# A change to a kernel

A Trainium2 kernel in raw Bass. Each change is traced through the code before it is run; then its result is given, and at the end why.

## The inputs

From the reference program:

~~~python
kernel_name = 'mk_vit_tower_d1_tok_img1024_r4_7aa954'
~~~

The reference program's inputs, by name, type and shape:

~~~text
x: float32 [64, 96, 96, 3]
L0_tok_W: float32 [768, 256]
L0_attn_latent_w: float32 [256, 72]
L0_attn_latent_b: float32 [72]
L0_attn_Wd_w: float32 [16, 256, 72]
L0_attn_Wd_b: float32 [16, 72]
L0_attn_out_w: float32 [1152, 256]
L0_attn_out_b: float32 [256]
L0_ffn_w_gate: float32 [1024, 256]
L0_ffn_w_up: float32 [1024, 256]
L0_ffn_w_down: float32 [256, 1024]
~~~

## The kernel

This version passes the check below. Parts that the changes do not touch are left out, as marked.

~~~python
from contextlib import ExitStack
import concourse.bass as bass
from concourse import mybir
ALU = mybir.AluOpType
ACT = mybir.ActivationFunctionType
AX = mybir.AxisListType
F32 = mybir.dt.float32
F32R = mybir.dt.float32r
F16 = mybir.dt.float16
BF16 = mybir.dt.bfloat16
I32 = mybir.dt.int32
P = 128
# ... lines 13 to 19 left out
C = 256
KC = C // P
H, L = 16, 72
I = 1024
# ... lines 24 to 29 left out
G = 8
# ... lines 31 to 34 left out
NJ = TOK // T8
REST = TOK - NJ * T8
PAIRS = G // 2
# ... lines 38 to 44 left out
def vit_tower(nc, x, consts, tok_w, lat_w, lat_b, wd_w, wd_b, out_w, out_b, w_gate, w_up, w_down, out):
    x_rows = x.rearrange("b (g p) w c -> (b g) (p w c)", p=PATCH)
    out_rows = out.rearrange("b (g w) c -> (b g) w c", w=GRID)
    with ExitStack() as whole:
        def sb(name, shape, dt, stack=whole):
            return stack.enter_context(nc.sbuf_tensor(name, shape, dt))
        def sem(name):
            return whole.enter_context(nc.semaphore(name))
        ps = whole.enter_context(nc.psum_tensor("ps", [P, 8, 512], F32))
# ... lines 54 to 57 left out
        h = sb("h", [P, TILES, C], F32)
# ... lines 59 to 65 left out
        ow_hi = sb("ow_hi", [P, LC, C], F16)
        ow_lo = sb("ow_lo", [P, LC, C], F16)
        wgT = sb("wgT", [P, KC, I], BF16)
        wuT = sb("wuT", [P, KC, I], BF16)
        wdT = sb("wdT", [P, NI, C], BF16)
# ... lines 71 to 79 left out
        ow = z[:, :, 0:C]
# ... lines 81 to 84 left out
        with ExitStack() as one:
# ... lines 86 to 89 left out
            tokw = sb("tokw", [P, FC, C], F32, one)
            tokw_hi = sb("tokw_hi", [P, FC, C], F32R, one)
            tokw_lo = sb("tokw_lo", [P, FC, C], F32R, one)
# ... lines 93 to 100 left out
            mv = sb("mv", [P, 2, 2], F32, one)
            std = sb("std", [P, 2], F32, one)
            rstd = sb("rstd", [P, 2], F32, one)
            xn = sb("xn", [P, 2, C], F32, one)
# ... lines 105 to 150 left out
            def since(t, n):
                return not isinstance(t, int) or t >= n
            def column(xnT, k, w):
                if isinstance(w, int) and w == 0:
                    k, w = k - 1, GRID
                view = xnT[:, :, k * P * GRID:(k + 1) * P * GRID].rearrange("p c (t w) -> p c t w", w=GRID)
                return view[:, :, :, bass.ds(w - 1, 1)].rearrange("p c t o -> p c (t o)")
# ... lines 158 to 167 left out
            def _(pool):
                for t in range(TILES):
# ... lines 170 to 173 left out
                    pool.tensor_scalar(xo[:, t % 2, :].rearrange("p (a r) -> p a r", r=RUN), xr[:, k % 2, :, w, :],
                                       1.0, None, ALU.mult).then_inc(x_ordered, 1)
            @block.scalar
            def _(act):
# ... lines 178 to 184 left out
                with nc.allow_non_contiguous_dma(reason="bias vectors"):
# ... lines 186 to 195 left out
                def step(k, w, u, has_last, has_tile, has_next):
# ... lines 197 to 199 left out
                    if has_tile:
                        act.wait_ge(embedded, t + 1)
                        nc.scalar.copy(h[:, bass.ds(BLOCKS * w + k, 1), :], ps[:, 4 + u:5 + u, 0:C]).then_inc(h_kept, 1)
                        act.wait_ge(mv_done, t + 1)
                        nc.scalar.activation(std[:, u:u + 1], mv[:, u, 1:2], ACT.Sqrt, bias=eps[:, 0:1]).then_inc(std_done, 1)
                    if has_last:
                        act.wait_ge(xn_transposed, t)
                        nc.scalar.copy(column(xnT_hi, k, w), ps[:, 7 - u, 0:C].rearrange("p (k t) -> p k t", k=KC)).then_inc(xn_hi, 1)
                act.wait_ge(memsets, 2)
                def weights(part):
# ... lines 210 to 213 left out
                    nc.scalar.activation(wq_hi[:, kc].rearrange("p c l h -> p (c l) h"), wd[:, kc].rearrange("p h m -> p m h"),
                                         ACT.Identity, scale=shrink[:, 0:1]).then_inc(w_hi_done, 1)
                    if kc == KC - 1:
                        nc.scalar.activation(lat_hi[:, :, :], lat[:, :, :], ACT.Identity, scale=shrink[:, 1:2]).then_inc(w_hi_done, 1)
                tower(act, lambda: x_high(0, 0), step, weights)
            @block.vector
            def _(dve):
# ... lines 221 to 228 left out
                dve.tensor_tensor(tokw_lo[:, :, :], tokw[:, :, :], tokw_hi[:, :, :].bitcast(F32), ALU.subtract).then_inc(tokw_split, 1)
                def x_low(t, u):
                    dve.wait_ge(x_hi, t + 1)
                    dve.tensor_tensor(xT_lo[:, u, :, :].rearrange("p (a c) t -> p a (c t)", a=2), ps[:, 2 * u:2 * u + 2, 0:3 * P],
                                      xT_hi[:, u, :, :].bitcast(F32).rearrange("p (a c) t -> p a (c t)", a=2), ALU.subtract).then_inc(x_split, 1)
                def step(k, w, u, has_last, has_tile, has_next):
# ... lines 235 to 237 left out
                    if has_tile:
                        tile = h[:, bass.ds(BLOCKS * w + k, 1), :].rearrange("p o c -> p (o c)")
# ... lines 240 to 244 left out
                        dve.bn_aggr(mv[:, u, :], stats[:, u, :]).then_inc(mv_done, 1)
                        dve.wait_ge(std_done, t + 1)
                        dve.reciprocal(rstd[:, u:u + 1], std[:, u:u + 1]).then_inc(rstd_done, 1)
# ... lines 248 to 250 left out
                        dve.tensor_scalar(xn[:, u, :], tile, mv[:, u, 0:1],
                                          rstd[:, u:u + 1], ALU.subtract, ALU.mult).then_inc(normed, 1)
                    if has_last:
                        dve.wait_ge(xn_hi, t)
                        dve.tensor_tensor(column(xnT_lo, k, w), ps[:, 7 - u, 0:C].rearrange("p (k t) -> p k t", k=KC),
                                          column(xnT_hi, k, w), ALU.subtract).then_inc(xn_split, 1)
                def ranges(part):
# ... lines 258 to 269 left out
                    dve.scalar_tensor_tensor(out=most[:, 0:2], in0=bias_most[:, :], scalar=1.0 / 16, in1=most[:, 0:2],
                                             op0=ALU.mult, op1=ALU.max).then_inc(prep, 1)
                    dve.wait_ge(most_turned, 1)
                    dve.tensor_reduce(most3[:, 0:1], ps[0:3, 7, C:C + P], AX.X, ALU.max).then_inc(prep, 1)
# ... lines 274 to 278 left out
                    dve.tensor_scalar(pow_diag[:, :], ident[0:3, 0:3], pow3[:, 0:1], None, ALU.mult).then_inc(prep, 1)
                    dve.wait_ge(pow_spread, 1)
                    dve.tensor_copy(grow[:, :], ps[:, 7, C + P:C + P + 3]).then_inc(prep, 1)
                    dve.wait_ge(prep, 13)
                    dve.reciprocal(shrink[:, :], grow[:, :]).then_inc(prep, 1)
                    dve.scalar_tensor_tensor(out=exp_scale[:, :], in0=grow[:, 0:1], scalar=0.25, in1=grow[:, 1:2],
                                             op0=ALU.mult, op1=ALU.mult).then_inc(prep, 1)
                    dve.tensor_tensor(out_scale[:, :], grow[:, 1:2], grow[:, 2:3], ALU.mult).then_inc(prep, 1)
                    dve.wait_ge(prep, 16)
                    dve.tensor_scalar(qbias[:, :], qbias[:, :], shrink[:, 0:1], None, ALU.mult).then_inc(prep, 1)
                    dve.tensor_scalar(kbias[:, :], kbias[:, :], shrink[0:L, 1:2], None, ALU.mult).then_inc(prep, 1)
                def weights(part):
# ... lines 291 to 295 left out
                    dve.scalar_tensor_tensor(out=wq_lo[:, kc].rearrange("p c l h -> p (c l) h"), in0=wd[:, kc].rearrange("p h m -> p m h"),
                                             scalar=shrink[:, 0:1], in1=wq_hi[:, kc].rearrange("p c l h -> p (c l) h"),
                                             op0=ALU.mult, op1=ALU.subtract).then_inc(w_split, 1)
                    if kc == KC - 1:
                        dve.wait_ge(w_hi_done, KC + 1)
                        dve.scalar_tensor_tensor(out=lat_lo[:, :, :], in0=lat[:, :, :], scalar=shrink[:, 1:2], in1=lat_hi[:, :, :],
                                                 op0=ALU.mult, op1=ALU.subtract).then_inc(w_split, 1)
# ... lines 303 to 305 left out
            def _(pe):
# ... lines 307 to 313 left out
                def step(k, w, u, has_last, has_tile, has_next):
# ... lines 315 to 317 left out
                    if has_tile:
# ... lines 319 to 321 left out
                        for c in range(FC):
                            for n, (a, wt) in enumerate(((xT_hi, tokw_hi), (xT_lo, tokw_hi), (xT_hi, tokw_lo))):
                                mm = pe.matmul(ps[:, 4 + u, 0:C], a[:, u, c, :], wt[:, c, :],
                                               start=(c == 0 and n == 0), stop=(c == FC - 1 and n == 2))
                        mm.then_inc(embedded, 1)
                    if has_last:
# ... lines 328 to 330 left out
                        for kc in range(KC):
                            mm = pe.transpose(ps[:, 7 - u, kc * P:(kc + 1) * P], xn[:, 1 - u, kc * P:(kc + 1) * P], ident[:, :])
# ... lines 333 to 336 left out
                def weights(part):
                    if part == 3:
                        pe.wait_ge(xn_split, GRID * 2)
                        pe.wait_ge(prep, 8)
                        pe.transpose(ps[0:3, 7, C:C + P], most[:, 0:3], ident[:, :]).then_inc(most_turned, 1)
                        pe.wait_ge(prep, 12)
                        pe.matmul(ps[:, 7, C + P:C + P + 3], ones[0:3, :], pow_diag[:, :], start=True, stop=True).then_inc(pow_spread, 1)
                        pe.wait_ge(prep, 13)
                tower(pe, lambda: None, step, weights)
        with ExitStack() as two:
# ... lines 347 to 429 left out
            def early(g, n):
                return isinstance(g, int) and g < n
# ... lines 432 to 473 left out
            def _(pe):
                def q_chunk(g, c, after_out):
# ... lines 476 to 485 left out
                    for kc in range(KC):
                        for high_w, xt in ((True, xnT_hi), (True, xnT_lo), (False, xnT_hi)):
# ... lines 488 to 491 left out
                            mm = pe.matmul(ps[0:m, Q_BANKS[c % 3], 0:GT], w, xt[:, kc, bass.ds(g * GT, GT)],
# ... lines 493 to 517 left out
                def turn(g, n):
# ... lines 519 to 528 left out
                    tiles = [NJ * G + q for q in range(PAIRS)] if n == 0 else \
                        [j * G + 2 * (n - 1) + b for b in range(2) for j in range(NJ)]
                    for q, t in enumerate(tiles):
# ... lines 532 to 608 left out
                for n in range(3):
                    pe.wait_ge(ternary_done, n + 1)
                    for b in range(2):
                        bank = ps[:, 2 + 2 * n + b, :].bitcast(BF16)
                        for q in range(8):
                            if n < 2:
                                src = ternary[n][:, q * C + b * P:q * C + (b + 1) * P]
# ... lines 616 to 621 left out
            def _(act):
                def q_high(g, c):
                    act.wait_ge(q_psum, QN * g + c + 1)
                    if c < LC:
                        if c == 0 and not early(g, 1):
                            act.wait_ge(q_moved, 16 * LC * g)
                        nc.scalar.activation(qp[:, c, 0, :], ps[:, Q_BANKS[c % 3], 0:GT], ACT.Identity, bias=qbias[:, c:c + 1]).then_inc(q_hi, 1)
                    else:
                        if not early(g, 1):
                            act.wait_ge(v_turned, g)
                        nc.scalar.activation(kst[:, :, 0:2, :],
                                             ps[0:L, Q_BANKS[c % 3], 0:GT].rearrange("p (i t) -> p i t", i=G).unsqueeze(2).to_broadcast([L, G, 2, TOK]),
                                             ACT.Identity, bias=kbias[:, 0:1]).then_inc(q_hi, 1)
# ... lines 635 to 648 left out
                def step(g, has_scores, has_values, has_out, has_q):
# ... lines 650 to 652 left out
                    def exp():
                        if has_scores:
                            act.wait_ge(less_top, g + 1)
                            nc.scalar.activation(e[:, :], e[:, :], ACT.Exp, scale=exp_scale[:, 0:1]).then_inc(exps, 1)
# ... lines 657 to 661 left out
                    for i in range(G):
# ... lines 663 to 665 left out
                        if early(g, 1) and i < 3:
                            part = slice(i * LC // 3, (i + 1) * LC // 3)
                            nc.scalar.activation(ow_hi[:, part, :], ow[:, part, :], ACT.Identity, scale=shrink[:, 2:3]).then_inc(ow_hi_done, 1)
# ... lines 669 to 679 left out
                    if has_scores:
# ... lines 681 to 684 left out
                        for n in range(NJ + 1):
                            _, m, w, tile = SEGS[n]
                            ins = nc.scalar.copy(ap[:, tile:tile + m, 0:3:2, 0:w],
                                                 seg(a, n).unsqueeze(2).to_broadcast([P, m, 2, w]))
                        ins.then_inc(share_hi, 1)
                    if has_out:
                        for m in (1, 0):
                            act.wait_ge(out_psum, 2 * (g - 2) + 2 - m)
                            nc.scalar.activation(outT[:, m, :].rearrange("p (w r) -> p w r", w=GRID)[:, :, bass.ds((g - 2) * (GT // GRID), GT // GRID)],
                                                 ps[:, m, 0:GT].rearrange("p (r w) -> p w r", w=GRID), ACT.Identity,
                                                 bias=obias[:, m:m + 1], scale=out_scale[:, 0:1]).then_inc(out_kept, 1)
# ... lines 696 to 698 left out
                def round_ffn():
# ... lines 700 to 704 left out
                    for n in range(3):
                        nc.scalar.activation(ffn[n], ffn[n], ACT.Identity, bias=magic[:, 0:1], scale=wscale[:, n:n + 1]).then_inc(w_rounded, 1)
# ... lines 707 to 712 left out
            def _(dve):
                def q_low(g, c):
                    dve.wait_ge(q_hi, QN * g + c + 1)
                    if c < LC:
                        dve.scalar_tensor_tensor(out=qp[:, c, 1, :], in0=ps[:, Q_BANKS[c % 3], 0:GT], scalar=qbias[:, c:c + 1],
                                                 in1=qp[:, c, 0, :], op0=ALU.add, op1=ALU.subtract).then_inc(q_lo, 1)
                    else:
                        dve.scalar_tensor_tensor(out=kst[:, :, 2, :], in0=ps[0:L, Q_BANKS[c % 3], 0:GT].rearrange("p (i t) -> p i t", i=G),
                                                 scalar=kbias[:, 0:1], in1=kst[:, :, 0, :],
                                                 op0=ALU.add, op1=ALU.subtract).then_inc(q_lo, 1)
                def tile_q(g):
# ... lines 724 to 726 left out
                    for part in range(2):
# ... lines 728 to 731 left out
                        ins = dve.tensor_copy(qt_rest[:, part, :, :].rearrange("l m (b h t) -> l (m b) h t", b=2, h=H),
                                              tokens[:, :, :, NJ * T8:TOK])
                    ins.then_inc(q_tiled, 1)
                def add_mask(g):
# ... lines 736 to 738 left out
                    for n in range(NJ):
                        _, m, w, _ = SEGS[n]
                        bank, col = ((3, 0), (3, 64), (2, 0), (2, 192))[n]
                        dve.tensor_tensor(seg(s, n), ps[:, bank, col:col + m * w].rearrange("p (m w) -> p m w", w=w),
                                          mask[:, 32 - w:32].unsqueeze(1).to_broadcast([P, m, w]), ALU.add)
                    for b in range(2):
                        half = slice(b * P // 2, (b + 1) * P // 2)
                        ins = dve.tensor_tensor(
                            seg(s, NJ)[half], ps[half, 3, 192:192 + 2 * TOK * PAIRS]
                            .rearrange("p (m b w) -> p m b w", b=2, w=TOK)[:, :, b, :],
                            mask[half, 32:68].unsqueeze(1).to_broadcast([P // 2, PAIRS, TOK]), ALU.add)
                    ins.then_inc(masked, 1)
                def take_top(g):
                    dve.wait_ge(masked, g + 1)
                    for n in range(NJ + 1):
                        _, m, w, tile = SEGS[n]
                        ins = dve.tensor_reduce(top[:, tile:tile + m], seg(s, n), AX.X, ALU.max)
                    ins.then_inc(top_done, 1)
                def totals(g):
                    dve.wait_ge(exps, g + 1)
                    for n in range(NJ + 1):
                        _, m, w, tile = SEGS[n]
                        ins = dve.tensor_reduce(total[:, tile:tile + m], seg(e, n), AX.X, ALU.add)
                    ins.then_inc(total_done, 1)
# ... lines 763 to 765 left out
                    dve.reciprocal(rtotal[:, :], total[:, :]).then_inc(rtotal_done, 1)
# ... lines 767 to 769 left out
                def z_part(g, i):
# ... lines 771 to 778 left out
                    elif i == 5:
                        dve.wait_ge(z_hi_done, 3 * (g - 1))
                        dve.tensor_tensor(z_lo[:, 0:ZD, :], z[:, 0:ZD, :], z_hi[:, 0:ZD, :], ALU.subtract).then_inc(z_lo_dve, 1)
                def step(g, has_scores, has_values, has_out, has_q):
                    def q(c):
                        if has_q:
                            q_low(g + 1, c)
                    if has_values:
                        aT_keep(g - 1, 1)
                    if has_scores:
                        add_mask(g)
                    q(0)
                    if has_scores:
                        take_top(g)
                    for i in range(G):
                        q(i + 1)
                        if early(g, 1) and i < 3:
                            part = slice(i * LC // 3, (i + 1) * LC // 3)
                            dve.wait_ge(ow_hi_done, i + 1)
                            dve.scalar_tensor_tensor(out=ow_lo[:, part, :], in0=ow[:, part, :], scalar=shrink[:, 2:3], in1=ow_hi[:, part, :],
                                                     op0=ALU.mult, op1=ALU.subtract).then_inc(ow_split, 1)
                        if has_out:
                            z_part(g, i)
                        if has_values and i == 1:
                            aT_keep(g - 1, 3)
                        if has_values and i == 3:
                            aT_keep(g - 1, 4)
                        if has_scores and i == 4:
                            totals(g)
                    q(LC)
                    if has_q:
                        tile_q(g + 1)
                    if has_scores:
                        dve.wait_ge(share_hi, g + 1)
                        for n in range(NJ + 1):
                            _, m, w, tile = SEGS[n]
                            ins = dve.tensor_tensor(ap[:, tile:tile + m, 1, 0:w], seg(a, n), ap[:, tile:tile + m, 0, 0:w], ALU.subtract)
                        ins.then_inc(share_lo, 1)
                def first():
                    dve.memset(ap[:, :, :, :], 0.0).then_inc(ap_zero, 1)
                    for c in range(QN):
                        q_low(0, c)
                    tile_q(0)
                pipeline(dve, step, first)
                dve.wait_ge(sums_spread, 1)
                dve.tensor_scalar(wmean[:, :], ps[:, 7, 0:3], 1.0 / (C * I), EPS, ALU.mult, ALU.max).then_inc(mean_steps, 1)
                dve.wait_ge(mean_steps, 1)
                dve.reciprocal(wscale[:, :], wmean[:, :]).then_inc(mean_steps, 1)
                dve.scalar_tensor_tensor(out=gu_scale[:, :], in0=wmean[:, 0:1], scalar=wmean[:, 0:1], in1=wmean[:, 1:2],
                                         op0=ALU.mult, op1=ALU.mult).then_inc(mean_steps, 1)
                dve.wait_ge(mean_steps, 3)
                dve.tensor_scalar(gu_scale[:, :], gu_scale[:, :], 127.0 ** -3, None, ALU.mult).then_inc(mean_steps, 1)
                for n in range(3):
                    dve.wait_ge(w_rounded, n + 1)
                    dve.tensor_scalar(ternary[n], ffn[n], MAGIC, 1.0, ALU.subtract, ALU.min).then_inc(w_clipped, 1)
                    dve.wait_ge(w_clipped, n + 1)
                    dve.tensor_scalar(ternary[n], ternary[n], -1.0, None, ALU.max).then_inc(ternary_done, 1)
                for n in range(3):
                    dve.wait_ge(ffn_turned, 2 * n + 2)
                    dst = (wgT[:, 1, :], wuT[:, 1, :], wdT[:, NI // 2:NI, :].rearrange("p n c -> p (n c)"))[n]
                    dve.tensor_copy(dst, ps[:, 3 + 2 * n, :].bitcast(BF16)).then_inc(ffn_kept_v, 1)
            @block.gpsimd
            def _(pool):
                def step(g, has_scores, has_values, has_out, has_q):
                    if has_scores:
                        pool.wait_ge(top_done, g + 1)
                        if not early(g, 1):
                            pool.wait_ge(shares, g)
                        for n in range(NJ + 1):
                            ins = pool.tensor_tensor(seg(e, n), seg(s, n), per_tile(top, n), ALU.subtract)
                        ins.then_inc(less_top, 1)
                    if has_out:
                        pool.wait_ge(z_hi_done, 3 * (g - 2) + 2)
                        pool.tensor_tensor(z_lo[:, ZD:LC, :], z[:, ZD:LC, :], z_hi[:, ZD:LC, :], ALU.subtract).then_inc(z_lo_pool, 1)
                    if has_scores:
                        pool.wait_ge(rtotal_done, g + 1)
                        if not early(g, 1):
                            pool.wait_ge(share_lo, g)
                        for n in range(NJ + 1):
                            ins = pool.tensor_tensor(seg(a, n), seg(e, n), per_tile(rtotal, n), ALU.mult)
                        ins.then_inc(shares, 1)
                pipeline(pool, step)
        with ExitStack() as three:
            outT_pair = sb("outT_pair", [P, KC, 2 * P], F32, three)
            stats = sb("stats3", [P, 2, 6], F32, three)
            mv = sb("mv3", [P, 2, 2], F32, three)
            std = sb("std3", [P, 2], F32, three)
            rstd = sb("rstd3", [P, 2], F32, three)
            xn = sb("xn3", [P, 2, C], F32, three)
            xmax = sb("xmax", [P, 2], F32, three)
            xabs = sb("xabs", [P, 2], F32, three)
            xsquare = sb("xsquare", [P, 2], F32, three)
            xinv = sb("xinv", [P, 2], F32, three)
            xscale = sb("xscale", [P, 2], F32, three)
            xround = sb("xround", [P, 2, C], F32, three)
            xq = sb("xq", [P, 2, C], BF16, three)
            xqT = sb("xqT", [P, 2, KC, P], BF16, three)
            relu = sb("relu", [P, I], F32, three)
            square = sb("square", [P, 2, I], F32, three)
            act_h = sb("act_h", [P, 2, I], F32, three)
            unit = sb("unit", [P, TILES], F32, three)
            hmax = sb("hmax", [P, 1], F32, three)
            habs = sb("habs", [P, 1], F32, three)
            hinv = sb("hinv", [P, 1], F32, three)
            hscale = sb("hscale", [P, 1], F32, three)
# ... lines 884 to 889 stand in the diff
            h_sum = sem("h_sum")
            stats3_done = sem("stats3_done")
            mv3_done = sem("mv3_done")
            std3_done = sem("std3_done")
            in_steps = sem("in_steps")
            xrounded = sem("xrounded")
            xq_done = sem("xq_done")
            xq_turned = sem("xq_turned")
            xqT_done = sem("xqT_done")
            gate_psum = sem("gate_psum")
            relu_done = sem("relu_done")
            square_done = sem("square_done")
            up_psum = sem("up_psum")
            h_done = sem("h_done")
            scale_steps = sem("scale_steps")
            rounded = sem("rounded")
            hq_done = sem("hq_done")
# ... lines 907 to 912 stand in the diff
            IS, SS = 9, 5
            block = three.enter_context(nc.Block())
            def there(n, count=TILES):
                return not isinstance(n, int) or 0 <= n < count
            def tower(eng, slot):
                for q in range(-2, 1):
                    for j in range(2):
                        slot(q, j, 2 * q + j)
                with eng.Fori(1, PAIRS3 - 2) as q:
                    for j in range(2):
                        slot(q, j, 2 * q + j)
                for q in range(PAIRS3 - 2, PAIRS3 + 1):
                    for j in range(2):
                        slot(q, j, 2 * q + j)
            def plain3(dve):
                dve.wait_ge(memsets, 3)
            @block.sync
            def _(sp):
                for w in range(GRID):
                    for k in range(BLOCKS):
                        sp.wait_ge(final, BLOCKS * w + k + 1)
                        sp.dma_start(out_rows[k * P:(k + 1) * P, w, :], h[:, BLOCKS * w + k, :]).then_inc(stored, 16)
                sp.wait_ge(stored, 16 * TILES)
            @block.tensor
            def _(pe):
                def slot(q, j, t):
                    if there(t + 1):
                        x = xqT[:, 1 - j, :, :]
                        pe.wait_ge(xqT_done, q + j + 1)
                        if there(t):
                            pe.wait_ge(relu_done, t + 1)
                        for half in range(2):
                            for kc in range(KC):
                                mm = pe.matmul(ps[:, 2 + half, :], x[:, kc, :], wgT[:, kc, half * 512:(half + 1) * 512],
                                               start=(kc == 0), stop=(kc == KC - 1))
                        mm.then_inc(gate_psum, 1)
# ... lines 949 to 955 stand in the diff
                    if there(t + 1):
                        if there(t):
                            pe.wait_ge(h_done, t + 1)
                        for half in range(2):
                            for kc in range(KC):
                                mm = pe.matmul(ps[:, 4 + half, :], x[:, kc, :], wuT[:, kc, half * 512:(half + 1) * 512],
                                               start=(kc == 0), stop=(kc == KC - 1))
                        mm.then_inc(up_psum, 1)
                    if j == 0 and there(q + 2, PAIRS3):
                        pe.wait_ge(pair_kept, q + 3)
                        if there(q + 1, PAIRS3):
                            pe.wait_ge(h_sum, q + 2)
                        for i in range(2):
                            for m in range(KC):
                                mm = pe.transpose(ps[:, 0, i * C + m * P:i * C + (m + 1) * P],
                                                  outT_pair[:, m, i * P:(i + 1) * P], ident[:, :])
                        mm.then_inc(o_turned, 1)
                    if j == 0 and there(q + 1, PAIRS3):
                        pe.wait_ge(xq_done, q + 2)
                        if there(q, PAIRS3):
                            pe.wait_ge(xqT_done, q + 1)
                        bank = ps[:, 1, :].bitcast(BF16)
                        for i in range(2):
                            for kc in range(KC):
                                mm = pe.transpose(bank[:, i * C + kc * P:i * C + (kc + 1) * P], xq[:, i, kc * P:(kc + 1) * P], identb[:, :])
                        mm.then_inc(xq_turned, 1)
                    if there(t - 1):
                        pe.wait_ge(hq_done, t)
                        if there(t - 2):
                            pe.wait_ge(hqT_done, t - 1)
                        bank = ps[:, 6, :].bitcast(BF16)
                        for n in range(NI):
                            mm = pe.transpose(bank[:, n * P:(n + 1) * P], hq[:, n * P:(n + 1) * P], identb[:, :])
                        mm.then_inc(hq_turned, 1)
                tower(pe, slot)
            @block.gpsimd
            def _(pool):
                def slot(q, j, t):
                    if j == 0 and there(q + 2, PAIRS3):
                        if there(q + 1, PAIRS3):
                            pool.wait_ge(o_turned, q + 2)
                        pool.tensor_copy(outT_pair[:, :, :], outT[:, :, bass.ds(2 * P * (q + 2), 2 * P)]).then_inc(pair_kept, 1)
                    if there(t + 1):
                        pool.wait_ge(relu_done, t + 2)
# ... lines 1000 to 1005 stand in the diff
                def slot(q, j, t):
                    if there(t + 1):
                        act.wait_ge(gate_psum, t + 2)
                        if there(t):
                            act.wait_ge(square_done, t + 1)
                        nc.scalar.activation(relu[:, :], ps[:, 2:4, :].rearrange("p a b -> p (a b)"), ACT.Relu).then_inc(relu_done, 1)
                    if j == 1 and there(q + 2, PAIRS3):
                        act.wait_ge(mv3_done, 2 * (q + 3))
                        nc.scalar.activation(std[:, :], mv[:, :, 1:2].rearrange("p i o -> p (i o)"), ACT.Sqrt, bias=eps[:, 0:1]).then_inc(std3_done, 1)
                    if there(t - 1):
                        act.wait_ge(scale_steps, SS * (t - 1) + 4)
                        if there(t - 2):
# ... lines 1018 to 1023 stand in the diff
                    if there(t - 1):
                        act.wait_ge(hq_turned, t)
                        nc.scalar.copy(hqT[:, :, :].rearrange("p n t -> p (n t)"), ps[:, 6, :].bitcast(BF16)).then_inc(hqT_done, 1)
                    if j == 1 and there(q + 2, PAIRS3):
                        act.wait_ge(in_steps, IS * (q + 2) + 8)
                        if there(q + 1, PAIRS3):
                            act.wait_ge(xq_done, q + 2)
                        for i in range(2):
                            ins = nc.scalar.activation(xround[:, i, :], xn[:, i, :], ACT.Identity, bias=magic[:, 0:1], scale=xscale[:, i:i + 1])
                        ins.then_inc(xrounded, 1)
                tower(act, slot)
            @block.vector
            def _(dve):
                def slot(q, j, t):
                    first_half = j == 0 and there(q + 2, PAIRS3)
                    second_half = j == 1 and there(q + 2, PAIRS3)
                    pair = h[:, bass.ds(2 * (q + 2), 2), :] if first_half or second_half else None
                    tiles = [h[:, bass.ds(2 * (q + 2) + i, 1), :].rearrange("p o c -> p (o c)") for i in range(2)] if pair is not None else None
                    n = IS * (q + 2)
                    s = SS * t
                    if there(t):
                        unit_t = unit[:, bass.ds(t, 1)]
                        dve.wait_ge(square_done, t + 1)
                        dve.wait_ge(up_psum, t + 1)
                        if there(t - 2):
                            dve.wait_ge(rounded, t - 1)
                        dve.tensor_tensor(act_h[:, j, :], square[:, j, :], ps[:, 4:6, :].rearrange("p a b -> p (a b)"), ALU.mult).then_inc(h_done, 1)
                    if there(t):
                        dve.wait_ge(h_done, t + 1)
                        dve.tensor_reduce(hmax[:, :], act_h[:, j, :], AX.X, ALU.max, apply_absolute_value=True).then_inc(scale_steps, 1)
                    if there(t - 1):
                        dve.wait_ge(rounded, t)
# ... lines 1056 to 1067 stand in the diff
                            dve.wait_ge(xq_turned, q + 1)
                        dve.tensor_scalar(xq[:, :, :], xround[:, :, :], MAGIC, 127.0, ALU.subtract, ALU.min).then_inc(xq_done, 1)
                    if there(t):
                        dve.wait_ge(scale_steps, s + 1)
                        dve.tensor_scalar(habs[:, :], hmax[:, :], unit_t, EPS, ALU.mult, ALU.max).then_inc(scale_steps, 1)
                    if first_half:
                        dve.wait_ge(o_turned, q + 3)
                        dve.tensor_tensor(pair, pair, ps[:, 0, :].rearrange("p (i c) -> p i c", i=2), ALU.add).then_inc(h_sum, 1)
                    if second_half:
                        dve.wait_ge(std3_done, q + 3)
                        dve.reciprocal(rstd[:, :], std[:, :]).then_inc(in_steps, 1)
                        dve.wait_ge(in_steps, n + 1)
                        for i in range(2):
                            dve.tensor_scalar(xn[:, i, :], tiles[i], mv[:, i, 0:1], rstd[:, i:i + 1], ALU.subtract, ALU.mult).then_inc(in_steps, 1)
                    if there(t):
                        dve.wait_ge(scale_steps, s + 2)
                        dve.reciprocal(hinv[:, :], habs[:, :]).then_inc(scale_steps, 1)
                    if first_half:
                        plain3(dve)
                        dve.wait_ge(h_sum, q + 3)
                        for i in range(2):
                            ins = dve.bn_stats(stats[:, i, :], tiles[i])
                        ins.then_inc(stats3_done, 1)
                    if second_half:
                        dve.wait_ge(in_steps, n + 3)
                        dve.tensor_reduce(xmax[:, :], xn[:, :, :], AX.X, ALU.max, apply_absolute_value=True).then_inc(in_steps, 1)
                    if there(t):
# ... lines 1095 to 1100 stand in the diff
                        plain3(dve)
                        dve.wait_ge(stats3_done, q + 3)
                        for i in range(2):
                            dve.bn_aggr(mv[:, i, :], stats[:, i, :]).then_inc(mv3_done, 1)
                    if second_half:
                        dve.wait_ge(in_steps, n + 4)
                        dve.tensor_scalar(xabs[:, :], xmax[:, :], EPS, None, ALU.max).then_inc(in_steps, 1)
                        dve.wait_ge(in_steps, n + 5)
                        dve.reciprocal(xinv[:, :], xabs[:, :]).then_inc(in_steps, 1)
                        dve.tensor_tensor(xsquare[:, :], xabs[:, :], xabs[:, :], ALU.mult).then_inc(in_steps, 1)
                        dve.wait_ge(in_steps, n + 6)
                        dve.tensor_scalar(xscale[:, :], xinv[:, :], 127.0, None, ALU.mult).then_inc(in_steps, 1)
                        dve.wait_ge(in_steps, n + 7)
                        dve.scalar_tensor_tensor(out=unit[:, bass.ds(2 * (q + 2), 2)], in0=xsquare[:, :], scalar=gu_scale[:, 0:1], in1=xabs[:, :],
                                                 op0=ALU.mult, op1=ALU.mult).then_inc(in_steps, 1)
                tower(dve, slot)
_INS = ['x', 'L0_tok_W', 'L0_attn_latent_w', 'L0_attn_latent_b', 'L0_attn_Wd_w', 'L0_attn_Wd_b', 'L0_attn_out_w',
        'L0_attn_out_b', 'L0_ffn_w_gate', 'L0_ffn_w_up', 'L0_ffn_w_down']
def _constants(np):
    p = np.arange(P)[:, None]
    full = np.where(np.arange(NJ * T8)[None] <= (NJ - 1) * T8 + p % T8, 0.0, -3e38)
    rest = np.where(np.arange(TOK)[None] <= NJ * T8 + p % REST, 0.0, -3e38)
    return np.concatenate([np.eye(P), full, rest], 1).astype(np.float32)
def kernel(**inputs):
    import numpy as _np
    import concourse.bacc as _bacc
    from concourse import mybir as _mybir
    from concourse.bass_utils import run_bass_kernel_spmd as _run
    nc = _bacc.Bacc("TRN2", target_bir_lowering=False, num_devices=1)
    arrays, args = {}, {}
    for name in _INS:
        a = _np.ascontiguousarray(inputs[name])
        arrays[f"in_{name}_dram"] = a
        args[name] = nc.dram_tensor(f"in_{name}_dram", a.shape, _mybir.dt.from_np(a.dtype), kind="ExternalInput").ap()
    consts = _constants(_np)
    arrays["in_consts_dram"] = consts
    consts_ap = nc.dram_tensor("in_consts_dram", consts.shape, F32, kind="ExternalInput").ap()
    out = nc.dram_tensor("out_0_dram", (IMAGES, TOK, C), F32, kind="ExternalOutput").ap()
    vit_tower(nc, args['x'], consts_ap, *[args[n] for n in _INS[1:]], out)
    r = _run(nc, [arrays], core_ids=[0])
    return r.results[0]["out_0_dram"]
~~~

## The check

Each version is built for the chip and then run in the instruction-level simulator with its race detector on. The run must end, and the outputs must be finite and agree with the reference within bounds. A version can fail by a data race, a semaphore race, a deadlock, NaN or inf, wrong values, a read of memory that it has not written, or a refusal by the build. The simulator fills memory that was never written with NaN and refuses most reads of bytes that still belong to an earlier tile.

## Change 1, to the kernel above

~~~diff
--- before.py
+++ after.py
@@ -884,6 +884,7 @@
             deq = sb("deq", [P, 2], F32, three)
             hround = sb("hround", [P, I], F32, three)
             hq = sb("hq", [P, I], BF16, three)
+            down = sb("down", [P, 2, C], F32, three)
             hqT = sb("hqT", [P, NI, P], BF16, three)
             pair_kept = sem("pair_kept")
             o_turned = sem("o_turned")
@@ -907,6 +908,7 @@
             hq_turned = sem("hq_turned")
             hqT_done = sem("hqT_done")
             down_psum = sem("down_psum")
+            down_kept = sem("down_kept")
             final = sem("final")
             stored = sem("stored")
             PAIRS3 = TILES // 2
@@ -949,7 +951,7 @@
                     if there(t - 2):
                         pe.wait_ge(hqT_done, t - 1)
                         if there(t - 3):
-                            pe.wait_ge(final, t - 2)
+                            pe.wait_ge(down_kept, t - 2)
                         for n in range(NI):
                             mm = pe.matmul(ps[:, 7, 0:C], hqT[:, n, :], wdT[:, n, :], start=(n == 0), stop=(n == NI - 1))
                         mm.then_inc(down_psum, 1)
@@ -1000,6 +1002,11 @@
                         if there(t - 1):
                             pool.wait_ge(h_done, t)
                         pool.tensor_tensor(square[:, 1 - j, :], relu[:, :], relu[:, :], ALU.mult).then_inc(square_done, 1)
+                    if there(t - 2):
+                        tile = h[:, bass.ds(t - 2, 1), :].rearrange("p o c -> p (o c)")
+                        pool.wait_ge(memsets, 4)
+                        pool.wait_ge(down_kept, t - 1)
+                        pool.tensor_tensor(tile, tile, down[:, j, :], ALU.add).then_inc(final, 1)
                 tower(pool, slot)
             @block.scalar
             def _(act):
@@ -1018,6 +1025,9 @@
                             act.wait_ge(hq_done, t - 1)
                         nc.scalar.activation(hround[:, :], act_h[:, 1 - j, :], ACT.Identity,
                                              bias=magic[:, 0:1], scale=hscale[:, 0:1]).then_inc(rounded, 1)
+                    if there(t - 2):
+                        act.wait_ge(down_psum, t - 1)
+                        nc.scalar.activation(down[:, j, :], ps[:, 7, 0:C], ACT.Identity, scale=deq[:, j:j + 1]).then_inc(down_kept, 1)
                     if j == 0 and there(q + 1, PAIRS3):
                         act.wait_ge(xq_turned, q + 2)
                         nc.scalar.copy(xqT[:, :, :, :].rearrange("p i k t -> p (i k t)"), ps[:, 1, :].bitcast(BF16)[:, 0:2 * C]).then_inc(xqT_done, 1)
@@ -1056,12 +1066,6 @@
                         if there(t - 2):
                             dve.wait_ge(hq_turned, t - 1)
                         dve.tensor_scalar(hq[:, :], hround[:, :], MAGIC, 127.0, ALU.subtract, ALU.min).then_inc(hq_done, 1)
-                    if there(t - 2):
-                        tile = h[:, bass.ds(t - 2, 1), :].rearrange("p o c -> p (o c)")
-                        dve.wait_ge(down_psum, t - 1)
-                        dve.wait_ge(scale_steps, SS * (t - 1))
-                        dve.scalar_tensor_tensor(out=tile, in0=ps[:, 7, 0:C], scalar=deq[:, j:j + 1], in1=tile,
-                                                 op0=ALU.mult, op1=ALU.add).then_inc(final, 1)
                     if j == 0 and there(q + 1, PAIRS3):
                         dve.wait_ge(xrounded, q + 2)
                         if there(q, PAIRS3):
@@ -1095,6 +1099,8 @@
                         dve.wait_ge(scale_steps, s + 3)
                         dve.scalar_tensor_tensor(out=hscale[:, :], in0=hinv[:, :], scalar=127.0, in1=unit_t,
                                                  op0=ALU.mult, op1=ALU.mult).then_inc(scale_steps, 1)
+                        if there(t - 2):
+                            dve.wait_ge(down_kept, t - 1)
                         dve.scalar_tensor_tensor(out=deq[:, j:j + 1], in0=habs[:, :], scalar=1.0 / 127, in1=wmean[:, 2:3],
                                                  op0=ALU.mult, op1=ALU.mult).then_inc(scale_steps, 1)
                     if first_half:
~~~

### Trace

1. The diff, hunk by hunk.
- H1: SBUF `down` [P, 2, C] F32, 2 KiB per partition.
- H2: semaphore `down_kept`.
- H3: before the down matmul into bank 7, PE waits for `down_kept` t-2 instead of `final` t-2.
- H4: gpsimd adds `down[:, j, :]` into the `h` tile t-2 and increments `final`. It waits for `memsets` 4 and `down_kept` t-1.
- H5: ScalarE copies bank 7, scaled by `deq[:, j:j+1]`, into `down[:, j, :]` and increments `down_kept`.
- H6: the DVE final block goes, with its waits `down_psum` t-1 and `scale_steps` SS*(t-1).
- H7: before writing `deq[:, j]`, DVE waits for `down_kept` t-1.

2. Operands. ScalarE may read PSUM fp32 and write SBUF, and a [P, 1] scale is accepted. gpsimd takes `h` and `down`, both SBUF. `down` is [P, C] per slot and matches the tile. H1 adds 2048 bytes; the whole total cannot be formed from the printed lines. No illegal operand.

3. Bank 7. Does PE overwrite it before ScalarE has read it? At t=3 PE waits for `down_kept` 1, which is tile 0's copy. At t=10 it waits for 8, which is tile 7, the previous tenant. At t=TILES+1 it waits for TILES-1, which is tile TILES-2. In the other direction ScalarE waits for `down_psum` t-1, the end of tile t-2's group. gpsimd does not read the bank. Closed on both sides by counts.

4. Is `deq` of tile t-2 ready when ScalarE reads it? It is the fifth `scale_steps` increment of tile t-2, value SS*(t-1). In slots with `there(t - 1)`, ScalarE has waited for SS*(t-1)+4, which exceeds it. At t=TILES+1 that wait is absent. The needed tile is TILES-1, whose `deq` is written in slot TILES-1. `down_psum` TILES follows `hqT_done`, `hq_turned` and `hq_done` of TILES-1, and DVE issues that `hq` in slot TILES, behind the `deq` write. The Trainium skill's TensorE page calls the DVE queue strict FIFO, and the kernel already relies on a last increment covering an earlier op, as with the two `bn_stats`. Ordered.

5. Overwriting `deq[:, j]` in slot t: tile t-2's reader is ScalarE in slot t, and H7 waits for `down_kept` t-1, exactly that read. The writes of t=0 and 1 have no earlier reader. Good.

6. Does H7 close a cycle? DVE slot t needs ScalarE's down copy of slot t. That needs PE's down matmul of slot t, which needs `hqT_done` t-1 from ScalarE slot t-1, which needs `hq_turned` t-1 from PE slot t-1 and `hq_done` t-1 from DVE slot t-1. ScalarE's earlier waits in slot t are `gate_psum` t+2 (PE, start of slot t), `square_done` t+1 (gpsimd slot t-1), `mv3_done` (DVE slot j=0), and `scale_steps` and `hq_done` (DVE slot t-1). PE's gate needs `relu_done` t+1 from slot t-1. gpsimd slot t-1 needs `down_kept` t-2 from ScalarE slot t-1. Every edge points back or earlier in the slot, so no cycle.

7. Does `memsets` reach 4? Printed waits ask for 2 and 3; the increments are on lines left out. This cannot be decided here, and no verdict rests on it.

8. The `h` tile. gpsimd reads it after `down_kept`, whose chain runs back through `hq`, `xq` and `xn` to DVE's `h_sum` add and its later reads. The next accessor is the output DMA, which waits for `final` BLOCKS*w+k+1. `final` now has gpsimd as its only incrementer, in tile order. Clean.

9. `down` has two slots. Question: when ScalarE writes `down[:, j, :]` for tile t-2 in slot t, has gpsimd finished reading tile t-4 from it? That read is in gpsimd's slot t-2 and its completion is `final` t-3. ScalarE has no wait on `final`, so an indirect link is needed.

10. Middle trip, t=10: ScalarE writes tile 8 over tile 6. It has waited for `square_done` 11, tile 10's square, issued by gpsimd in slot 9, after the add of tile 6 in slot 8. Each Q7 core takes its instructions in order, and a semaphore completion covers all eight, so that square covers the add. Steady state is ordered, by the relu wait.

11. First trips: slots 2 and 3 write `down[:, 0]` and `down[:, 1]` for tiles 0 and 1, with no earlier reader. Slot 4 has `square_done` 5, from gpsimd slot 3, after tile 0's add in slot 2. Ordered.

12. Last trips. The relu wait sits under `if there(t + 1)`, so it ends with slot TILES-2, where ScalarE waits for `square_done` TILES-1. That square was issued in gpsimd slot TILES-3, *before* the same slot's add of tile TILES-5. In slot TILES-1 ScalarE writes tile TILES-3 into `down[:, 1]`, over tile TILES-5. Nothing on ScalarE itself orders that.

13. Can another engine carry the order? In slot TILES-1 ScalarE waits for `scale_steps` SS*(TILES-2)+4, from DVE slot TILES-2, which had waited for only `square_done` TILES-1. `hq_done` TILES-2 is also from DVE slot TILES-2. `down_psum` TILES-2 comes from PE, which has from DVE at most `hq_done` TILES-2, of that same DVE slot; its `hqT_done` wait leads back to ScalarE. The last `pair_kept` wait is at t=TILES-6. None reaches the add of TILES-5.

14. Slot TILES: ScalarE writes tile TILES-2 over TILES-4 in `down[:, 0]`. `scale_steps` SS*(TILES-1)+4 leads through DVE to `square_done` TILES, the last square, issued in gpsimd slot TILES-2 ahead of that slot's add of tile TILES-4. Again uncovered. Slot TILES+1 writes over TILES-3, whose add comes after every square, and no engine but the sync queue waits on `final`. Three write-after-read pairs stay open.

15. Weighing: an unordered overwrite of `down` in the last three slots, present on every schedule as a missing ordering even if gpsimd usually arrives in time. Values would probably stay right, so the race detector is what should meet it. The unseen `memsets` total is a lesser doubt towards a hang. The forecast is a data race on `down` between ScalarE's write and gpsimd's read.

Verdict before the run: it fails with a data race (chance of passing: 10 in 100).

### Result

The version failed with a data race.

~~~text
RaceCondition: Single-core race (core 0)
WRITE(down) without proper synchronization with prior op READ(down) which is Pool instruction #151, but this WRITE is only synchronized with Pool instructions through #150.
Prior Instruction I-4598 :  PL TensorTensor wait:S[down_kept]>=14 out=[dt.float32@h_set+3328:[[4608, 128], [1, 256]]] in=[dt.float32@h_set+3328:[[4608, 128], [1, 256]], dt.float32@down_set+256:[[512, 128], [1, 256]]] op=AluOpType.add  update:S[final]++1
Current Instruction I-4748 : ACT Activation wait:S[down_psum]>=16 out=[dt.float32@down_set+256:[[512, 128], [1, 256]]] in=[dt.float32@ps_set+3584:[[4096, 128], [1, 256]], 0, dt.float32@deq_set+1:[[2, 128], [1, 1]], 0] func=ActivationFunctionType.Identity  update:S[down_kept]++1
~~~

## Trying a fix

Step 12 found it: with TILES 18, down_psum>=16 on the current line is ScalarE slot 17 writing tile 15, and down_kept>=14 on the prior line is gpsimd's add of tile 13. H5 lacks final>=14; steps 13 and 14 show slots 18 and 19 equally open.

~~~diff
--- before.py
+++ after.py
@@ -1027,4 +1027,6 @@
                                              bias=magic[:, 0:1], scale=hscale[:, 0:1]).then_inc(rounded, 1)
                     if there(t - 2):
+                        if not there(t + 1):
+                            act.wait_ge(final, t - 3)
                         act.wait_ge(down_psum, t - 1)
                         nc.scalar.activation(down[:, j, :], ps[:, 7, 0:C], ACT.Identity, scale=deq[:, j:j + 1]).then_inc(down_kept, 1)
~~~

Slots 17, 18 and 19 now wait for final 14, 15 and 16, the adds of tiles 13, 14 and 15. Earlier slots keep square_done, so no loop trip asks for a negative count. Those adds lie in gpsimd slots 15 to 17 and need only earlier ScalarE copies, so no cycle. No space is added. The remaining doubt is the deq read in slot 19, not yet reached. Chance of passing: 90 in 100.

The patched version passed the check.

The pass confirms that waiting for `final` 14, 15 and 16 in slots 17, 18 and 19 closes the reported pair and leaves no later fault for this check; the patched version was not run on a chip. It cures the fault, adding three waits, and gives up only letting ScalarE run past those adds. The forecast's "need only earlier ScalarE copies" is false: in slots 15 and 16 gpsimd first waits for `relu_done` and `h_done`. No cycle follows. The try also cites steps 13 and 14 for slots 18 and 19, but step 13 is about slot 17, and step 14 alone shows the other two.

## Why change 1 failed

The rule, from the message and the code, is that an engine whose compute instruction overwrites a buffer that another engine reads must be synchronized past that engine's last read; a wait on an op issued just ahead of that read does not count. Before the change there was no `down`: DVE read bank 7 and added into `h` itself, and PE waited for `final`.

The Trainium skill's architecture page calls unsynchronized access between engines a real hazard, so a chip is exposed too, though corruption there was not run.

The trace in hindsight. The forecast was right. Steps 12 and 13 decided it: the relu wait ends with slot TILES-2, and no other engine carries the order. Steps 9 to 11 rightly cleared the earlier trips, which the patched version leaves to `square_done`. Step 7 left the `memsets` total open; the result settles it, since gpsimd got past `memsets` 4. Step 14's two further overwrites are not named by the message; the patched version covers both, though no run tested them alone. Step 15's view that values would probably stay right was not run.

To carry over. When a double-buffered handoff moves to another engine with no direct wait back from the reader, find which indirect semaphore protects slot reuse, and check the pipeline's last trips, where the block holding that wait stops running before the writer does.
